# A change to a kernel

A Trainium2 kernel in raw Bass. Each change is traced through the code before it is run; then its result is given, and at the end why.

## The inputs

From the reference program:

~~~python
kernel_name = 'mk_seq_postln_d2_jaxref_r8_1ad02a'
~~~

The reference program's inputs, by name, type and shape:

~~~text
L0_attn_x: float32 [4, 512, 256]
L0_attn_Wq: float32 [256, 256]
L0_attn_Wk: float32 [256, 256]
L0_attn_Wv: float32 [256, 256]
L0_attn_Wo: float32 [256, 256]
L0_attn_Wb: float32 [256, 16]
L0_ffn_amp_w: float32 [256, 256]
L0_ffn_amp_b: float32 [256]
L0_ffn_ph_w: float32 [256, 256]
L0_ffn_ph_b: float32 [256]
L0_ffn_ent_w: float32 [2, 256, 1024]
L0_ffn_ent_b: float32 [2, 1024]
L0_ffn_ent_pw: float32 [2, 1024, 256]
L0_ffn_ent_pb: float32 [2, 256]
L0_ffn_path_w: float32 [2, 2, 256, 256]
L0_ffn_path_b: float32 [2, 2, 256]
L0_ffn_phase: float32 [2, 2, 256]
L0_ffn_ln3_g: float32 [2, 256]
L0_ffn_ln3_b: float32 [2, 256]
L0_ffn_ln4_g: float32 [2, 256]
L0_ffn_ln4_b: float32 [2, 256]
L1_attn_c_attn_w: float32 [288, 256]
L1_attn_c_attn_b: float32 [288]
L1_attn_c_proj_w: float32 [256, 256]
L1_attn_c_proj_b: float32 [256]
L1_ffn_Wg: float32 [256, 8]
L1_ffn_W: float32 [8, 256, 256]
L1_ffn_b: float32 [8, 256]
~~~

## The kernel

This version passes the check below. Parts that the changes do not touch are left out, as marked.

~~~python
from contextlib import ExitStack
import numpy as np
import concourse.bass as bass
from concourse import mybir
ALU = mybir.AluOpType
ACT = mybir.ActivationFunctionType
AX = mybir.AxisListType
F32 = mybir.dt.float32
BF16 = mybir.dt.bfloat16
P = 128
B, N, D, H = 4, 512, 256, 16
HD = D // H
KD = D // P
R = 32
NT = N // R
G4 = 4
NG = NT // G4
HG = H // 4
CH = 16
EPS_L2, EPS_LN = 1e-6, 1e-5
SCALE = HD ** -0.5
SLOT = 32
NGRP = B * HG
# ... lines 24 to 30 left out
    def sem(name):
        held.append(nc.alloc_semaphore(prefix + name))
        return held[-1]
    return sem
def bcast(ap, dims):
    return bass.AP(tensor=ap.tensor, offset=ap.offset, ap=[list(ap.ap[0])] + [list(d) for d in dims])
def rows_bcast(dram, offset, n):
    return bass.AP(tensor=dram.tensor, offset=dram.offset + offset, ap=[[0, P], [1, n]])
def phase_qkv(nc, g):
    with ExitStack() as ctx:
        sb = lambda n, s, d=F32: ctx.enter_context(nc.sbuf_tensor(n, s, d))
        sem = semaphores(nc, ctx, "")
        WC = 3 * D + H
        w = sb("l0_wqkvb", [P, KD, WC])
        xT = sb("l0_xT", [P, G4, KD, P])
        qk = g.QKR
        t1 = sb("rope_t1", [P, G4, 2 * D])
        t2 = sb("rope_t2", [P, G4, 2 * D])
        qp = sb("q_slot_rows", [P, G4, H, 32])
        QKT = [g.rows32k[:, 8 * 2 * D:].rearrange("p (x b i) -> p x b i", x=8, b=B), sb("q_kb_T", [P, 8, B, P])]
        cosT, sinT = sb("rope_cos", [P, NT, HD]), sb("rope_sin", [P, NT, HD])
        ss = sb("k_sumsq", [P, G4, H])
        ld_x, ld_w, ld_c = sem("x_loaded"), sem("w_loaded"), sem("consts_loaded")
# ... lines 54 to 62 stand in the diff
        block = ctx.enter_context(nc.Block())
        @block.sync
        def _(sp):
            for b in range(B):
                sp.dma_start(g.X[R * b:R * b + R, :, :], x_d[b].rearrange("(c i) d -> i c d", i=R)).then_inc(ld_x, 16)
            sp.dma_start(g.idf[:, :], g.ident_d).then_inc(ld_c, 16)
            sp.dma_start(cosT[:, :, :], g.cos_d).then_inc(ld_c, 16)
            sp.dma_start(sinT[:, :, :], g.sin_d).then_inc(ld_c, 16)
            for q in range(NG):
                sp.wait_ge(qt_sb, G4 * (q + 1))
                sp.wait_ge(kk_sb, 2 * G4 * (q + 1))
                for x, r0, n in [(0, 0, P)] + [(1, SLOT * j + HD, HD) for j in range(4)]:
                    sp.dma_start(g.heads_d[x, r0:r0 + n].rearrange("p (x b n) -> p (x b) n", x=HG, b=B)[:, :, q * P:(q + 1) * P],
# ... lines 76 to 92 stand in the diff
                    act.wait_ge(v_ps, c - G4 + 1)
                nc.scalar.copy(xT[:, c % G4, :, :], ps[:, c % 2, 0:KD * P].rearrange("p (k m) -> p k m", k=KD)).then_inc(xT_sb, 1)
            def rows(c):
                act.wait_ge(qk_ps, c + 1)
                if c >= 8 and c % G4 == 0:
                    act.wait_ge(kn_ok, c // G4 - 1)
                nc.scalar.copy(qk[:, c % 8, :], ps[:, 2 + c % 2, :]).then_inc(qk_sb, 1)
            def operands(c):
                q, o = c // G4, c % G4 * R
                act.wait_ge(op_ps, 2 * c + 2)
                nc.scalar.copy(g.KT[:, :, c, :], ps[:, 6, :].rearrange("p (g m) -> p g m", g=HG)).then_inc(kk_sb, 1)
                if q >= 2 and c % G4 == 0:
                    act.wait_ge(heads_st[q % 2], 16 * 5 * (q // 2))
                nc.scalar.copy(QKT[q % 2][:, 4:8, :, o:o + R], ps[:, 6, :].rearrange("p (x b i) -> p x b i", x=4, b=B)).then_inc(kk_sb, 1)
            for q in range(NG + 1):
                for j in range(G4):
                    if q < NG:
                        transposed(q * G4 + j)
                        rows(q * G4 + j)
                if q < NG:
# ... lines 113 to 121 left out
                if q < NG:
                    act.wait_ge(ss_ok, q + 1)
                    act.wait_ge(pad_ok, 3)
                    nc.scalar.activation(ss[:, :, :], ss[:, :, :], ACT.Sqrt, bias=g.eps[:, 1:2]).then_inc(rs_ok, 1)
        @block.vector
        def _(dve):
            nc.vector.memset(g.eps[:, 0:1], EPS_LN).then_inc(pad_ok, 1)
            nc.vector.memset(g.eps[:, 1:2], EPS_L2).then_inc(pad_ok, 1)
            nc.vector.memset(qp[:, :, :, :], 0.0).then_inc(pad_ok, 1)
# ... lines 131 to 134 left out
            def group(q):
# ... lines 136 to 143 left out
                else:
                    dve.wait_ge(rot_ok, 2 * q)
# ... lines 146 to 148 left out
                nc.vector.tensor_tensor(t1v, qv, cv, ALU.mult).then_inc(cos_ok, 1)
# ... lines 150 to 155 left out
                dve.wait_ge(sin_ok, 4 * (q + 1))
                dve.wait_ge(cos_ok, q + 1)
                nc.vector.tensor_tensor(qk[:, rs, D:], t1[:, :, D:], t2[:, :, D:], ALU.add).then_inc(rot_ok, 1)
                dve.wait_ge(rs_ok, 2 * q + 1)
                nc.vector.reciprocal(ss[:, :, :], ss[:, :, :]).then_inc(rs_ok, 1)
                dve.wait_ge(pad_ok, 3)
                if q:
                    dve.wait_ge(op_ps, 2 * q * G4 - 1)
                nc.vector.tensor_tensor(qp[:, :, :, HD:2 * HD], t1v[:, :, 0:H, :], t2[:, :, 0:D].rearrange("p c (h e) -> p c h e", e=HD), ALU.add).then_inc(rot_ok, 1)
            def q_operands(c):
                q, o = c // G4, c % G4 * R
                dve.wait_ge(op_ps, 2 * c + 1)
                if q >= 2 and c % G4 == 0:
                    dve.wait_ge(heads_st[q % 2], 16 * 5 * (q // 2))
                nc.vector.tensor_copy(QKT[q % 2][:, 0:4, :, o:o + R], ps[:, 7, :].rearrange("p (x b i) -> p x b i", x=4, b=B)).then_inc(qt_sb, 1)
            for q in range(NG + 1):
                if q < NG:
# ... lines 173 to 177 left out
                if q < NG:
                    group(q)
        @block.gpsimd
        def _(pool):
            def group(q):
# ... lines 183 to 187 left out
                if q:
                    pool.wait_ge(rot_ok, 2 * q)
                nc.gpsimd.tensor_tensor(t2[:, :, D:], qk[:, rs, D:], qk[:, rs, D:], ALU.mult).then_inc(sq_ok, 1)
                for h in (0, H):
                    if h:
                        pool.wait_ge(ss_ok, q + 1)
                    for lo, hi in ((0, 8), (8, 0)):
                        sv = bcast(sinT[:, gs, lo:lo + 8], [[HD, G4], [0, H], [1, 8]])
                        nc.gpsimd.tensor_tensor(t2v[:, :, h:h + H, lo:lo + 8], qv[:, :, h:h + H, hi:hi + 8], sv, ALU.mult).then_inc(sin_ok, 1)
                pool.wait_ge(rs_ok, 2 * q + 2)
                pool.wait_ge(rot_ok, 2 * q + 1)
# ... lines 199 to 204 left out
            for q in range(NG):
                group(q)
        @block.tensor
        def _(pe):
# ... lines 209 to 229 left out
            def operands(c):
                q, j = c // G4, c % G4
                def heads(n, src):
                    for x in range(HG):
                        last = nc.tensor.transpose(ps[:, 6 + n % 2, x * P:(x + 1) * P], src[:, 4 * x:4 * x + 4, :].rearrange("p h e -> p (h e)"), g.idf[:, :])
                    last.then_inc(op_ps, 1)
                pe.wait_ge(rot_ok, 2 * (q + 1))
# ... lines 237 to 251 left out
            for j in range(G4):
                operands((NG - 1) * G4 + j)
def phase_delta(nc, g):
    ps = g.ps
    UW = g.KT
    NV, NB2 = 3, 2 * NT
    with ExitStack() as both:
        sb = lambda n, s, d=F32: both.enter_context(nc.sbuf_tensor(n, s, d))
        VA = sb("v_new", [P, NV, H, 2 * HD])
        IS = sb("eye_and_state", [P, 2, B, 2, 2, HD])
        eye, minus, half = sb("slot_eye", [P, 2 * HD]), sb("slot_minus_one", [P, 2]), sb("half_rows", [P, 2])
        delta_blocks(nc, g, ps, UW, VA, IS, eye, minus, half)
        delta_scan(nc, g, ps, UW, VA, IS, minus, half, NV, NB2)
def delta_blocks(nc, g, ps, UW, VA, IS, eye, minus, half):
    with ExitStack() as ctx:
        sb = lambda n, s, d=F32: ctx.enter_context(nc.sbuf_tensor(n, s, d))
        sem = semaphores(nc, ctx, "")
        AT = g.AT
        L = sb("block_A", [P, CH, H, CH])
        T = sb("block_inv", [P, CH, H, CH])
        tmp = sb("update", [P, 64 * CH])
        bl, bh = sb("block_beta", [P, CH, H]), sb("block_beta_by_slot", [P, CH, H])
        ND, NQ = 3, NT // 4
        TD = [t.rearrange("p (c x h i) -> p c x h i", c=2, x=2 * B, h=H) for t in (g.rows32k[:, 0:2 * P * H], g.rows32k[:, 2 * P * H:4 * P * H],
# ... lines 276 to 282 left out
        block = ctx.enter_context(nc.Block())
        def diagonal(copy, c, b):
            r = slice(R * b, R * b + R)
            src = ps[r, 4 * (c % 2):4 * (c % 2) + 4, :].rearrange("p j (q m) -> p j q m", q=HG)[:, :, :, R * b:R * b + R].rearrange("p j q (f m) -> p j q f m", f=2)
            return copy(AT[r, c, :, :, :, :].rearrange("p f j q m -> p j q f m"), src)
        def uw_rows(copy, c):
            return copy(UW[:, :, c, :], ps[:, c % 4, :].rearrange("p (q m) -> p q m", q=HG))
        def load_blocks(eng, q, hf):
            eng.wait_ge(gram_st[q], 16)
            for b in range(B):
                p0 = 2 * NT * b + 8 * q + hf
                src = bass.AP(tensor=g.gram_d.tensor, offset=((R * b + CH * hf) * NT + 4 * q) * 2 * CH * H + hf * CH * H,
                              ap=[[2 * CH * H, 4], [NT * 2 * CH * H, CH], [1, CH * H]])
                eng.dma_start(L[p0:p0 + 7:2, :, :, :].rearrange("p j h i -> p j (h i)"), src).then_inc(l_ok, 16)
        def load_inverse(eng, n, hf):
            if n < ND:
                eng.wait_ge(td_zero, 1 if n < 2 else 2)
            else:
                eng.wait_ge(uw_ps, 2 * (n - ND) + 2)
            eng.wait_ge(inv_st, 16)
            for b in range(B):
                r0, p0 = R * b + CH * hf, 2 * NT * b + 4 * n + hf
                src = bass.AP(tensor=g.inv_d.tensor, offset=p0 * CH * CH * H, ap=[[CH * H, CH], [2 * CH * CH * H, 2], [1, CH * H]])
                eng.dma_start(TD[n % ND][r0:r0 + CH, :, 2 * b + hf, :, :].rearrange("p c h i -> p c (h i)"), src).then_inc(td_ld[n % ND], 16)
        @block.tensor
        def _(pe):
            for c in range(NT):
                if c >= 2:
                    for i in range(2):
                        pe.wait_ge(at_ok[i], 2 * (c - 1))
                for gq in range(HG):
                    for j in range(4):
                        kt = g.KT[SLOT * j:SLOT * j + HD, gq, c, :]
                        last = nc.tensor.matmul(ps[:, 4 * (c % 2) + j, gq * P:(gq + 1) * P], kt, kt, start=True, stop=True)
                last.then_inc(gram_ps, 1)
            for i in range(2):
                pe.wait_ge(at_ok[i], 2 * NT)
            for c in range(NT):
                n = c // 2
                if c % 2 == 0:
                    pe.wait_ge(td_ld[n % ND], 16 * 8 * (n // ND + 1))
                if c >= 4:
                    pe.wait_ge(uw_ok[c % 2], c // 2 - 1)
                for gq in range(HG):
                    for j in range(4):
                        last = nc.tensor.matmul(ps[SLOT * j:SLOT * j + SLOT, c % 4, gq * P:(gq + 1) * P], g.VK[:, c, 4 * gq + j, :],
                                                TD[n % ND][:, c % 2, :, HG * j + gq, :], start=True, stop=True)
# ... lines 330 to 335 stand in the diff
                    diagonal(nc.vector.tensor_copy, c, b).then_inc(at_ok[0], 1)
            dve.wait_ge(l_ok, 16 * 2 * B * NQ)
            dve.wait_ge(bh_ok, 1)
            for j in range(0, CH, 4):
                lj = L[:, j:j + 4, :, j + 1:].rearrange("p j h i -> p (j h) i")
                nc.vector.tensor_tensor(lj, lj, bcast(bh[:, j:j + 4, :], [[1, 4 * H], [0, CH - 1 - j]]), ALU.mult).then_inc(la_ok, 1)
            dve.wait_ge(t_init, CH + 1)
            for j in range(CH - 1):
                n_m, n_i = j + 1, CH - 1 - j
                t = bcast(tmp[:, :], [[H * n_i, n_m], [n_i, H], [1, n_i]])
                a = bcast(L[:, j, :, j + 1:], [[0, n_m], [CH, H], [1, n_i]])
                tj = bcast(T[:, 0:1, :, j:j + 1], [[H * CH, n_m], [CH, H], [0, n_i]])
                ti = T[:, 0:n_m, :, j + 1:]
                if j == 0:
                    dve.wait_ge(la_ok, CH // 4)
                if j:
                    dve.wait_ge(t_step, 2 * j)
                nc.vector.tensor_tensor(t, a, tj, ALU.mult).then_inc(t_step, 1)
                dve.wait_ge(t_step, 2 * j + 1)
                nc.vector.tensor_tensor(ti, ti, t, ALU.subtract).then_inc(t_step, 1)
            for c in range(0, NT, 2):
                dve.wait_ge(uw_ps, c + 1)
# ... lines 358 to 363 stand in the diff
                    diagonal(nc.scalar.copy, c, b).then_inc(at_ok[1], 1)
                if c % 4 == 3 and c > 3:
                    load_blocks(act, c // 4 - 1, 1)
            load_blocks(act, NQ - 1, 1)
            for n in range(ND):
                load_inverse(act, n, 1)
            for c in range(1, NT, 2):
                act.wait_ge(uw_ps, c + 1)
                uw_rows(nc.scalar.copy, c).then_inc(uw_ok[1], 1)
                if c // 2 + ND < NT // 2:
# ... lines 374 to 379 stand in the diff
                nc.gpsimd.memset(T[:, m, :, m], 1.0).then_inc(t_init, 1)
            pool.wait_ge(bl_ok, 16 * 2 * B)
            nc.gpsimd.tensor_copy(bh[:, :, :].rearrange("p i (j q) -> p i j q", j=4), bl[:, :, :].rearrange("p i (q j) -> p i j q", j=4)).then_inc(bh_ok, 1)
            nc.gpsimd.memset(VA[:, :, :, :], 1.0).then_inc(start_ok, 1)
            pool.wait_ge(ld, 48)
            for f in range(2):
                for q in range(2):
                    nc.gpsimd.tensor_copy(IS[:, f, :, :, q, :], bcast(eye[:, :], [[0, B], [HD, 2], [1, HD]])).then_inc(start_ok, 1)
            pool.wait_ge(l_ok, 16 * 2 * B * NQ)
            nc.gpsimd.memset(g.rows32k[:, :], 0.0).then_inc(td_zero, 1)
            pool.wait_ge(t_step, 2 * (CH - 1))
            nc.gpsimd.memset(L[:, :, :, :], 0.0).then_inc(td_zero, 1)
        @block.sync
        def _(sp):
            sp.wait_ge(g.beta_st, 16)
            for b in range(B):
                for hf in range(2):
                    src = bass.AP(tensor=g.beta_d.tensor, offset=(R * b + CH * hf) * NT * H, ap=[[H, NT], [NT * H, CH], [1, H]])
                    p0 = 2 * NT * b + hf
                    sp.dma_start(bl[p0:p0 + 2 * NT - 1:2, :, :], src).then_inc(bl_ok, 16)
            sp.dma_start(eye[:, :], g.chain_d[:, 0:2 * HD]).then_inc(ld, 16)
            sp.dma_start(minus[:, :], g.chain_d[:, 2 * HD:2 * HD + 2]).then_inc(ld, 16)
            sp.dma_start(half[:, :], g.chain_d[:, 2 * HD + 2:2 * HD + 4]).then_inc(ld, 16)
            for q in range(NQ):
                for i in range(2):
                    sp.wait_ge(at_ok[i], 8 * (q + 1))
                sp.dma_start(g.gram_d[:, 4 * q:4 * q + 4, :], AT[:, 4 * q:4 * q + 4, :, :, :, :].rearrange("p c f j q m -> p c (f j q m)")).then_inc(gram_st[q], 16)
                if q:
                    load_blocks(sp, q - 1, 0)
            load_blocks(sp, NQ - 1, 0)
            sp.wait_ge(t_step, 2 * (CH - 1))
            sp.dma_start(g.inv_d[:, :], T[:, :, :, :].rearrange("p m h i -> p (m h i)")).then_inc(inv_st, 16)
            for n in range(NT // 2):
                load_inverse(sp, n, 0)
            sp.wait_ge(ld, 48)
# ... lines 415 to 421 stand in the diff
        va_out = [sem(f"v_new_stored{i}") for i in range(NV)]
        block = ctx.enter_context(nc.Block())
        VO = 2 * 2 * HD
        @block.tensor
        def _(pe):
            for s in range(NB2):
                c = s // 2
                for f in range(2):
                    if s:
                        pe.wait_ge(is_ok[f], 2 * s)
                    for q in range(2):
                        for x in range(2):
                            for b in range(B):
# ... lines 435 to 437 left out
                if s + 1 < NB2:
                    for f in range(2):
                        pe.wait_ge(vn_ok[f], s + 1)
                        for q in range(2):
                            for x in range(2):
                                h0 = 4 * (2 * f + q) + 2 * x
                                for b in range(B):
# ... lines 445 to 449 left out
        def _(dve):
            for s in range(1, NB2):
                for f in range(2):
                    if s > 1:
                        dve.wait_ge(is_ok[f], 2 * s - 2)
                    dve.wait_ge(su_ps[f], s)
                    for j in range(2):
                        st = IS[:, f, :, j, :, :].rearrange("p b q e -> p b (q e)")
                        nc.vector.scalar_tensor_tensor(out=st, in0=ps[:, 4 * f:4 * f + 4, 2 * HD * j:2 * HD * (j + 1)], scalar=minus[:, j:j + 1], in1=st,
                                                       op0=ALU.mult, op1=ALU.add).then_inc(is_ok[f], 1)
        @block.scalar
        def _(act):
            for s in range(NB2):
                for f in range(2):
                    act.wait_ge(vn_ps[f], s + 1)
                    if s >= NV:
                        act.wait_ge(va_out[s % NV], 16 * B * (s // NV))
# ... lines 467 to 476 stand in the diff
            for s in range(NB2):
                c, hf = s // 2, s % 2
                for f in range(2):
                    sp.wait_ge(vn_ok[f], s + 1)
                for b in range(B):
                    i0, r0 = R * (c % 4) + CH * hf, R * b + CH * hf
                    sp.dma_start(g.VN[i0:i0 + CH, b, c // 4, :], VA[r0:r0 + CH, s % NV, :, :].rearrange("p h e -> p (h e)")).then_inc(va_out[s % NV], 16)
            for i in range(NV):
                sp.wait_ge(va_out[i], 16 * B * len(range(i, NB2, NV)))
            sp.wait_ge(mask_ld, 16)
KEYS = [[(0, 0)], [(1, 512), (3, 896)], [(2, 1024)]]
SPAN = [(0, 512), (512, 512), (1024, 256)]
ROWS = [[(3, 0)], [(1, 0)], [(1, 0)], [(3, 0)], [(2, 0), (0, 384)], [(2, 0), (0, 384)]]
UNITS = 6
PTW = 1280
PV_AT = {1: [(0, 0)], 2: [(1, 512)], 3: [(2, 1024)], 4: [(3, 896)]}
def row_units(G, k):
    n = (G + 1, k + 3) if k < 3 else (G + 2, k - 3)
    return [n] if 0 <= n[0] < NGRP else []
ROW_ORDER = []
for _G in range(-2, NGRP):
    for _k in range(UNITS):
        ROW_ORDER += row_units(_G, _k)
        if _k == 4 and 0 <= _G + 1 < NGRP:
            ROW_ORDER.append((_G + 1, UNITS))
# ... lines 502 to 509 stand in the diff
        sem = semaphores(nc, ctx, f"{name}_")
        ps = g.ps
        PT = sb("probs", [P, 2, 4, PTW])
        QM = sb("q_and_max", [P, 2, N])
        mx = sb("neg_max_rows", [P, 2, 4, P])
        junk = sb("masked_scores", [P, 2, 2, N], BF16)
        zero_ok, row_ps, row_ok = sem("max_rows_zeroed"), sem("score_rows_psum"), sem("row_unit_done")
        e_ps, x_ok, p_ok, pv_ok, ot_sb = (sem("scoresT_psum"), sem("exponentials"), sem("masked_probs"), sem("pv_done"), sem("out_group_sbuf"))
        block = ctx.enter_context(nc.Block())
        PV_BANK = 3
        def e_bank(G, u, i):
            return (2 * UNITS * G + 2 * u + i) % 3
# ... lines 522 to 524 left out
        def _(sp):
            if streamed:
                for b in range(g.NS, B):
                    sp.wait_ge(e_ps, 2 * UNITS * HG * (b - g.NS + 1))
                    load_heads(sp, g, b)
        @block.tensor
        def _(pe):
            def scoresT(G, u, i, part):
                b, gq, j = G // HG, G % HG, 2 * (u % 2) + i
# ... lines 534 to 537 left out
                    if u == 0 and i == 0:
                        pe.wait_ge(row_ok, ROW_AT[G, UNITS] + 1)
                kb, o = KEYS[u // 2][part]
                o -= SPAN[u // 2][0]
                w = N - kb * P
                r = slice(SLOT * j, SLOT * j + SLOT)
                mm = nc.tensor.matmul(ps[:, e_bank(G, u, i), o:o + w], KT(b, gq)[r, kb * P:(kb + 1) * P], QM[r, G % 2, kb * P:N], start=True, stop=True)
                if part == len(KEYS[u // 2]) - 1:
                    mm.then_inc(e_ps, 1)
            def rows(G, u, i, part):
                b, gq, j = G // HG, G % HG, 2 * (u % 2) + i
                if part == 0 and i == 0:
# ... lines 550 to 556 stand in the diff
                mm = nc.tensor.matmul(ps[:, row_bank(G, u, i), o:o + w], QT(b, gq)[r, t * P:(t + 1) * P], KT(b, gq)[r, 0:w], start=True, stop=True)
                if part == len(ROWS[u]) - 1 and i == 1:
                    mm.then_inc(row_ps, 1)
            def maxT(G):
                pe.wait_ge(row_ok, max(ROW_AT[G, UNITS] - 1, ROW_AT[G, UNITS - 1] + 1))
                for t in range(4):
                    last = nc.tensor.transpose(ps[:, row_bank(G, UNITS, 0), t * P:(t + 1) * P], mx[:, G % 2, t, :], g.idf[:, :])
                last.then_inc(row_ps, 1)
            def pv(G, kb, o):
                b, gq = G // HG, G % HG
                if kb == 0:
                    pe.wait_ge(p_ok, 2 * UNITS * (G + 1))
                    if G:
                        pe.wait_ge(ot_sb, G)
                w = N - kb * P
                for j in range(4):
                    last = nc.tensor.matmul(ps[SLOT * j:SLOT * j + SLOT, PV_BANK, kb * P:N], va(b, kb, 4 * gq + j), PT[:, G % 2, j, o:o + w], start=(kb == 0), stop=(kb == 3))
# ... lines 574 to 593 left out
        def _(dve):
            nc.vector.memset(mx[:, :, :, :], 0.0).then_inc(zero_ok, 1)
            dve.wait_ge(zero_ok, 1)
            for n, (G, u) in enumerate(ROW_ORDER):
                b, gq = G // HG, G % HG
                dve.wait_ge(row_ps, n + 1)
                if u < UNITS:
                    h0 = 2 * (u % 2)
                    for t, o in ROWS[u]:
                        w = (t + 1) * P
                        for i in range(2):
                            out = mx[:, G % 2, t, SLOT * (h0 + i) + max_row:SLOT * (h0 + i) + max_row + 1]
                            last = nc.vector.tensor_tensor_reduce(out=junk[:, ROW_AT[G, u] % 2, i, o:o + w], in0=ps[:, row_bank(G, u, i), o:o + w], in1=g.maskq[:, N - w:N], scale=-1.0,
                                                                  scalar=3.0e38, op0=ALU.add, op1=ALU.min, accum_out=out)
                    last.then_inc(row_ok, 1)
                else:
                    if G >= 2:
                        dve.wait_ge(e_ps, 2 * UNITS * (G - 1))
                    nc.vector.tensor_tensor(QM[:, G % 2, :], QT(b, gq), ps[:, row_bank(G, UNITS, 0), :], ALU.add).then_inc(row_ok, 1)
        @block.scalar
        def _(act):
            def out_group(G):
                b, gq = G // HG, G % HG
                act.wait_ge(pv_ok, G + 1)
                nc.scalar.copy(OT[:, gq, :, R * b:R * b + R], ps[:, PV_BANK, :].rearrange("p (c i) -> p c i", c=NT)).then_inc(ot_sb, 1)
            for G in range(NGRP):
                for u in range(UNITS):
                    for i in range(2):
                        act.wait_ge(e_ps, 2 * UNITS * G + 2 * u + i + 1)
                        if u == 0 and i == 0 and G >= 2:
                            act.wait_ge(pv_ok, G - 1)
                        o, w = SPAN[u // 2]
                        nc.scalar.activation(PT[:, G % 2, 2 * (u % 2) + i, o:o + w], ps[:, e_bank(G, u, i), 0:w], ACT.Exp, scale=SCALE).then_inc(x_ok, 1)
                    if u == 5 and G:
                        out_group(G - 1)
            out_group(NGRP - 1)
        @block.gpsimd
        def _(pool):
            for G in range(NGRP):
                for u in range(UNITS):
                    for part, (kb, o) in enumerate(KEYS[u // 2]):
                        if part == 0:
                            pool.wait_ge(x_ok, 2 * UNITS * G + 2 * u + 2)
                        d = PT[:, G % 2, 2 * (u % 2):2 * (u % 2) + 2, o:o + P]
                        last = nc.gpsimd.affine_select(out=d, in_=d, pattern=[[0, 2], [1, P]], compare_op=ALU.is_ge, fill=0.0, base=0, channel_multiplier=-1)
                    last.then_inc(p_ok, 2)
class LayerNorm:
    def __init__(self, nc, ctx, name, eps):
        self.nc = nc
        sb = lambda n, s: ctx.enter_context(nc.sbuf_tensor(f"{name}_{n}", s, F32))
        sem = semaphores(nc, ctx, f"{name}_")
# ... lines 645 to 677 left out
def phase_out_proj(nc, g, name, OT, load_w, bias):
    with ExitStack() as ctx:
        sb = lambda n, s, d=F32: ctx.enter_context(nc.sbuf_tensor(f"{name}_{n}", s, d))
        sem = semaphores(nc, ctx, f"{name}_")
        ps = g.ps
        rec = sb("inv_sum", [P, 2, H])
        on = sb("heads", [P, 2, D])
# ... lines 685 to 690 left out
        block = ctx.enter_context(nc.Block())
        @block.sync
        def _(sp):
            load_w(sp, w_ld)
        @block.tensor
        def _(pe):
            def rows(c):
                if c >= 2:
                    pe.wait_ge(on_ok, c - 1)
                for q in range(HG):
# ... lines 701 to 757 left out
        def _(act):
            for c in range(NT):
                act.wait_ge(t_ps, c + 1)
                if c >= 2:
                    act.wait_ge(y_ps, c - 1)
                nc.scalar.copy(onT[:, c % 2, :, :], ps[:, 2 + c % 2, 0:KD * P].rearrange("p (k m) -> p k m", k=KD)).then_inc(t_sb, 1)
                if c >= 3:
                    ln.std(act, c - 3)
            for c in range(NT - 3, NT):
                ln.std(act, c)
        @block.gpsimd
        def _(pool):
            if bias is not None:
                for c in range(NT):
                    nc.gpsimd.tensor_tensor(g.X[:, c, :], g.X[:, c, :], bias[:, :], ALU.add).then_inc(b_ok, 1)
def alloc_ffn_weights(nc, g, ctx):
    F4 = 4 * D
    sb = lambda n, s: ctx.enter_context(nc.sbuf_tensor(f"wt_{n}", s, F32))
# ... lines 776 to 796 left out
def phase_weights(nc, g):
    F4 = 4 * D
    KF = F4 // P
    with ExitStack() as ctx:
        sb = lambda n, s, d=F32: ctx.enter_context(nc.sbuf_tensor(f"wt_{n}", s, d))
        sem = semaphores(nc, ctx, f"wt_")
# ... lines 803 to 806 left out
        mod_st, sin_ok, tp, te, wp, we = (sem("modulation"), sem("sines"), sem("transposed"), sem("evacuated"), sem("product"), sem("product_out"))
        block = ctx.enter_context(nc.Block())
        @block.sync
        def _(sp):
            load_l1_qkv(sp, g)
        NLD = 8 + 6 + 10
        @block.vector
        def _(dve):
# ... lines 815 to 833 left out
            dve.wait_ge(sin_ok, 1)
# ... lines 835 to 850 left out
        def _(act):
            act.wait_ge(mod_st, 9)
            nc.scalar.activation(ph[:, :, :], ph[:, :, :], ACT.Sin).then_inc(sin_ok, 1)
            for i in range(2 * KF + 1):
                act.wait_ge(tp, i + 1)
                if i < 2 * KF:
                    l, k = i // KF, i % KF
                    nc.scalar.copy(ewT[:, l, k, :], ps[:, i % 4, 0:D]).then_inc(te, 1)
                else:
                    nc.scalar.copy(ebT[:, :], ps[:, i % 4, 0:2 * KF]).then_inc(te, 1)
# ... lines 861 to 884 left out
def phase_ffn(nc, g):
    with ExitStack() as ctx:
        sb = lambda n, s, d=F32: ctx.enter_context(nc.sbuf_tensor(f"ffn_{n}", s, d))
        sem = semaphores(nc, ctx, f"ffn_")
# ... lines 889 to 901 left out
        block = ctx.enter_context(nc.Block())
# ... lines 903 to 942 left out
        def _(act):
# ... lines 944 to 955 left out
            for q in range(NG):
# ... lines 957 to 961 left out
            for q in range(NG):
# ... lines 963 to 977 left out
        def _(dve):
# ... lines 979 to 982 left out
            for q in range(NG):
# ... lines 984 to 1021 left out
        def _(pool):
            for q in range(NG):
# ... lines 1024 to 1050 left out
def load_l1_qkv(sp, g):
# ... lines 1052 to 1060 left out
    for j in range(4):
        for x in range(HG + 1):
            o = HD * (4 * x + j) if x < HG else D
            sp.dma_start(g.qk_bias[SLOT * j:SLOT * j + HD, x:x + 1], bass.AP(tensor=cb.tensor, offset=o, ap=[[1, HD], [1, 1]])).then_inc(g.l1_ld, 16)
    sp.dma_start(g.v_bias[:, :], rows_bcast(cb, D + HD, HD)).then_inc(g.l1_ld, 16)
    sp.dma_start(g.cpb[:, :], rows_bcast(d["L1_attn_c_proj_b"], 0, D)).then_inc(g.l1_ld, 16)
L1_LOADS = 5 + 4 * (HG + 1) + 2
def phase_l1_qkv(nc, g):
    with ExitStack() as ctx:
        sb = lambda n, s, d=F32: ctx.enter_context(nc.sbuf_tensor(f"l1q_{n}", s, d))
        sem = semaphores(nc, ctx, f"l1q_")
        ps = g.ps
        ca, cp, vb = g.ca, g.cp, g.v_bias
        wq, wv = sb("c_attn_slotsT", [P, KD, HG + 1, 4, SLOT]), sb("c_attn_vT", [P, KD, HD])
        xT = sb("xT", [P, KD, B, N])
        ld = g.l1_ld
        pad_ok, w_ps, w_sb, t_ps, t_sb, q_ps, q_sb, v_ps, v_ok, one = (
            sem("slots_zeroed"), sem("wT_psum"), sem("wT_sbuf"), sem("xT_psum"), sem("xT_sbuf"), sem("qT_psum"), sem("qT_sbuf"), sem("v_psum"), sem("v_ok"), sem("ones"))
        block = ctx.enter_context(nc.Block())
        NU = (HG + 1) * B
        @block.tensor
        def _(pe):
# ... lines 1083 to 1099 left out
            for b in range(B):
# ... lines 1101 to 1105 left out
            for u in range(NU):
                b, x = u // (HG + 1), u % (HG + 1)
# ... lines 1108 to 1113 left out
        def _(act):
            act.wait_ge(pad_ok, 1)
            for j in range(5):
                act.wait_ge(w_ps, j + 1)
                src = ps[:, j % 2, 0:KD * P].rearrange("p (k m) -> p k m", k=KD)
                if j < 2:
                    nc.scalar.copy(wq[:, :, 2 * j:2 * j + 2, :, 0:HD].rearrange("p k x j e -> p k (x j) e"), src.rearrange("p k (h e) -> p k h e", e=HD)).then_inc(w_sb, 1)
                elif j == 2:
                    nc.scalar.copy(wq[:, :, HG, :, 0:HD], bass.AP(tensor=src.tensor, offset=src.offset, ap=[list(src.ap[0]), [P, KD], [0, 4], [1, HD]]))
                    nc.scalar.copy(wv[:, :, :], src[:, :, HD:2 * HD]).then_inc(w_sb, 2)
                else:
                    nc.scalar.copy(g.cpT[:, :, (j - 3) * P:(j - 2) * P], src).then_inc(w_sb, 1)
            for c in range(NT):
                act.wait_ge(t_ps, c + 1)
                nc.scalar.copy(xT[:, :, :, c * R:(c + 1) * R], ps[:, 2 + c % 2, 0:KD * P].rearrange("p (k b i) -> p k b i", k=KD, b=B)).then_inc(t_sb, 1)
            for u in range(NU):
                b, x = u // (HG + 1), u % (HG + 1)
                act.wait_ge(q_ps, u + 1)
                dst = g.QT1[:, x, b, :] if x < HG else g.KT1[:, b, :]
                nc.scalar.activation(dst, ps[:, 4 + u % 2, :], ACT.Identity, bias=g.qk_bias[:, x:x + 1]).then_inc(q_sb, 1)
        @block.vector
        def _(dve):
            nc.vector.memset(wq[:, :, :, :, :], 0.0).then_inc(pad_ok, 1)
            nc.vector.memset(g.VA1[:, :, :], 1.0).then_inc(one, 1)
            dve.wait_ge(one, 1)
            dve.wait_ge(v_ps, 1)
            nc.vector.tensor_tensor(g.VA1[:, :, 0:HD], ps[:, 6, 0:16 * HD].rearrange("p (t e) -> p t e", e=HD), bcast(vb[:, :], [[0, 16], [1, HD]]), ALU.add).then_inc(v_ok, 1)
def phase_moe(nc, g):
    with ExitStack() as ctx:
        sb = lambda n, s, d=F32: ctx.enter_context(nc.sbuf_tensor(f"moe_{n}", s, d))
        sem = semaphores(nc, ctx, f"moe_")
# ... lines 1145 to 1158 left out
        block = ctx.enter_context(nc.Block())
# ... lines 1160 to 1163 left out
        def _(sp):
            for c in range(NT):
                sp.wait_ge(ln.y_ok, c + 1)
                for b in range(B):
                    sp.dma_start(g.out[b, c * R:(c + 1) * R, :], g.X[R * b:R * b + R, c, :]).then_inc(st, 16)
            sp.wait_ge(st, 16 * B * NT)
        @block.tensor
        def _(pe):
# ... lines 1172 to 1202 left out
            for q in range(NG):
# ... lines 1204 to 1208 left out
            pe.wait_ge(ct_sb, NG)
# ... lines 1210 to 1214 left out
        def _(act):
            for c in range(NT):
                act.wait_ge(t_ps, c + 1)
                nc.scalar.copy(xT[:, c, :, :], ps[:, c % 2, 0:KD * P].rearrange("p (k m) -> p k m", k=KD)).then_inc(t_sb, 1)
            act.wait_ge(gt, 3)
            nc.scalar.activation(pr[:, :, :], lg[:, :, :], ACT.Exp).then_inc(ex_ok, 1)
            for q in range(NG):
                act.wait_ge(ct_ps, q + 1)
                nc.scalar.copy(cT[:, q * G4:(q + 1) * G4, :], ps[0:E, q % 2, :].rearrange("p (c m) -> p c m", c=G4)).then_inc(ct_sb, 1)
            for c in range(NT):
                ln.std(act, c)
        @block.gpsimd
        def _(pool):
            for e in range(E):
                nc.gpsimd.memset(order[:, e:e + 1], float(E - e)).then_inc(or_ok, 1)
# ... lines 1230 to 1272 left out
                add(c)
                ln.mean_var(dve, c)
                if c:
                    normalize(c - 1)
            normalize(NT - 1)
def program(nc, g, upto=99):
    with ExitStack() as ctx:
        sb = lambda n, s, d=F32: ctx.enter_context(nc.sbuf_tensor(n, s, d))
        g.ps = ctx.enter_context(nc.psum_tensor("psum", [P, 8, 512], F32))
        g.out_stored = ctx.enter_context(nc.semaphore("output_stored"))
        g.X = sb("x_rows", [P, NT, D])
        g.idf = sb("identity", [P, P])
# ... lines 1285 to 1292 stand in the diff
        g.AT = rows32k[:, :].rearrange("p (c f j q m) -> p c f j q m", c=NT, f=2, j=4, q=HG)
        g.VN = rows32k[:, :].rearrange("p (b k n) -> p b k n", b=B, k=4)
        with ExitStack() as c2:
            sb2 = lambda n, s, d=F32: c2.enter_context(nc.sbuf_tensor(n, s, d))
            g.VK = sb2("v_and_k_rows", [P, NT, H, 2 * HD])
            g.KBP = sb2("kb_slot_rows", [P, NT, H, SLOT])
            g.KT = sb2("kT", [P, HG, NT, P])
            g.beta = sb2("beta", [P, NT, H])
            phase_qkv(nc, g)
            if upto <= 1:
                return
            phase_delta(nc, g)
# ... lines 1305 to 1307 left out
        g.qk_bias, g.v_bias = sb("qk_bias", [P, HG + 1]), sb("v_bias", [P, HD])
        g.l1_ld, g.ffn_ld, g.phase_ld = (ctx.enter_context(nc.semaphore(n)) for n in ("l1_params_loaded", "ffn_params_loaded", "ffn_phase_loaded"))
        with ExitStack() as c2:
            OT = c2.enter_context(nc.sbuf_tensor("l0_heads_out", [P, HG, NT, P], F32))
            with g.ring:
                phase_attention(nc, g, "l0", OT, lambda b, gq: g.QS[:, b % g.NS, gq, :], lambda b, gq: g.KS[:, b % g.NS, gq, :], True, 0,
                                lambda b, kb, h: g.VN[:, b, kb, 32 * h:32 * h + 32])
            sb2 = lambda n, s, d=F32: c2.enter_context(nc.sbuf_tensor(n, s, d))
# ... lines 1316 to 1335 left out
        g.we_ld = ctx.enter_context(nc.semaphore("expert_weights_loaded"))
        with ExitStack() as c2:
            sb2 = lambda n, s, d=F32: c2.enter_context(nc.sbuf_tensor(n, s, d))
            OT = sb2("l1_heads_out", [P, HG, NT, P])
            g.cpT, g.VA1 = sb2("c_projT", [P, KD, D]), sb2("v1_rows", [P, B * 4, 2 * HD])
            with ExitStack() as c3:
                g.QT1 = c3.enter_context(nc.sbuf_tensor("l1_q_heads", [P, HG, B, N], F32, side="right"))
                g.KT1 = c3.enter_context(nc.sbuf_tensor("l1_k_heads", [P, B, N], F32, side="right"))
# ... lines 1344 to 1357 left out
def consts():
    low = np.float32(-3e38)
    q, k = np.arange(P)[:, None], np.arange(P)[None, :]
    slot, slot_head = np.arange(P)[:, None] % SLOT, np.arange(P)[:, None] // SLOT
    col, head = np.arange(2 * HD)[None, :] % HD, np.arange(2 * HD)[None, :] // HD
    inv = (1.0 / (np.float32(10000.0) ** (np.arange(0, HD, 2, dtype=np.float32) / np.float32(HD)))).astype(np.float32)
    th = (np.arange(N, dtype=np.float32)[:, None] * inv).astype(np.float32)
    cos, sin = np.cos(th), np.sin(th)
    lay = lambda a: np.ascontiguousarray(np.tile(a.reshape(NT, R, HD).transpose(1, 0, 2), (B, 1, 1)), dtype=np.float32)
    return {
        "ident": np.eye(P, dtype=np.float32),
        "maskq": np.concatenate([np.zeros((P, N - P), np.float32), np.where(k > q, low, np.float32(0))], 1),
        "chain": np.concatenate([np.where((slot < HD) & (slot_head % 2 == head) & (slot == col), 1, 0), np.where((slot_head % 2 == np.arange(2)[None, :]) & (slot >= HD), -1, 0),
                                 np.arange(P)[:, None] % R // CH == np.arange(2)[None, :]], 1).astype(np.float32),
        "ones": np.ones((1, N), np.float32),
        "slot_one": np.tile((np.arange(P)[:, None] % SLOT == HD) & (np.arange(HG + 1)[None, :] == HG), 1).astype(np.float32),
# ... lines 1374 to 1379 left out
def build(nc, arrays, upto=99):
# ... lines 1381 to 1384 left out
    g.ident_d, g.maskq_d, g.slot_one_d, g.chain_d, g.ones_d, g.cos_d, g.sin_d = (d[n] for n in ("ident", "maskq", "slot_one", "chain", "ones", "cos", "sin"))
    g.out = nc.dram_tensor("out_0_dram", (B, N, D), F32, kind="ExternalOutput").ap()
    scratch = lambda n, s, t: nc.dram_tensor(n, s, t, kind="Internal").ap()
    g.heads_d = scratch("heads_scratch", (2, P, HG * B * N), F32)
# ... lines 1389 to 1400 left out
~~~

## The check

Each version is built for the chip and then run in the instruction-level simulator with its race detector on. The run must end, and the outputs must be finite and agree with the reference within bounds. A version can fail by a data race, a semaphore race, a deadlock, NaN or inf, wrong values, a read of memory that it has not written, or a refusal by the build. The simulator fills memory that was never written with NaN and refuses most reads of bytes that still belong to an earlier tile.

## Change 1, to the kernel above

~~~diff
--- before.py
+++ after.py
@@ -54,9 +54,9 @@
         xT_ps, xT_sb = sem("xT_in_psum"), sem("xT_in_sbuf")
         qk_ps, v_ps, qk_sb, v_sb = sem("qk_in_psum"), sem("v_in_psum"), sem("qk_in_sbuf"), sem("v_in_sbuf")
         bexp, beta_ok = sem("beta_exp"), sem("beta_steps")
-        pad_ok, ones_st, cos_ok, sin_ok, rot_ok = sem("pads_filled"), sem("ones_rows_stored"), sem("cos_product"), sem("sin_product"), sem("rotated")
+        pad_ok, cos_ok, sin_ok, rot_ok = sem("pads_filled"), sem("cos_product"), sem("sin_product"), sem("rotated")
         sq_ok, ss_ok, rs_ok, kn_ok, kb_ok, kr_ok = (sem("k_squared"), sem("k_sums"), sem("k_rsqrt"), sem("kn_rows"), sem("kb_slot_rows"), sem("k_rows"))
-        heads_st = [sem(f"heads_stored{i}") for i in range(2)]
+        heads_st = g.heads_st
         op_ps, kk_sb, qt_sb = sem("operandT_psum"), sem("kT_and_kbT_sbuf"), sem("qT_sbuf")
         ps = g.ps
         x_d = g.x_in
@@ -76,17 +76,11 @@
                                  QKT[q % 2][r0:r0 + n, 4 * x:4 * x + 4, :, :].rearrange("p x b n -> p (x b) n")).then_inc(heads_st[q % 2], 16)
             sp.wait_ge(beta_ok, 2 * NG)
             sp.dma_start(g.beta_d, g.beta[:, :, :].rearrange("p c h -> p (c h)")).then_inc(g.beta_st, 16)
-            for i in range(2):
-                sp.wait_ge(heads_st[i], 16 * 5 * NG // 2)
-            sp.wait_ge(ones_st, 16 * 4)
         @block.scalar
         def _(act):
             for j, wd in enumerate((g.Wq, g.Wk, g.Wv)):
                 act.dma_start(w[:, :, j * D:(j + 1) * D], wd.rearrange("(k p) n -> p k n", p=P)).then_inc(ld_w, 16)
             act.dma_start(w[:, :, 3 * D:], g.Wb.rearrange("(k p) n -> p k n", p=P)).then_inc(ld_w, 16)
-            for j in range(4):
-                ones = bass.AP(tensor=g.ones_d.tensor, offset=0, ap=[[0, HD], [0, HG * B], [1, N]])
-                act.dma_start(g.heads_d[1, SLOT * j:SLOT * j + HD].rearrange("p (x n) -> p x n", n=N), ones).then_inc(ones_st, 16)
             def transposed(c):
                 act.wait_ge(xT_ps, c + 1)
                 if c >= G4:
@@ -330,6 +324,7 @@
                 last.then_inc(uw_ps, 1)
         @block.vector
         def _(dve):
+            dve.wait_ge(g.heads_st[0], 16 * 5 * NG // 2)
             for c in range(NT):
                 dve.wait_ge(gram_ps, c + 1)
                 for b in range(2):
@@ -358,6 +353,7 @@
                 uw_rows(nc.vector.tensor_copy, c).then_inc(uw_ok[0], 1)
         @block.scalar
         def _(act):
+            act.wait_ge(g.heads_st[0], 16 * 5 * NG // 2)
             for c in range(NT):
                 act.wait_ge(gram_ps, c + 1)
                 for b in range(2, B):
@@ -374,6 +370,8 @@
                     load_inverse(act, c // 2 + ND, 1)
         @block.gpsimd
         def _(pool):
+            for i in range(2):
+                pool.wait_ge(g.heads_st[i], 16 * 5 * NG // 2)
             nc.gpsimd.memset(T[:, :, :, :], 0.0).then_inc(t_init, 1)
             pool.wait_ge(t_init, 1)
             for m in range(CH):
@@ -415,7 +413,7 @@
 def delta_scan(nc, g, ps, UW, VA, IS, minus, half, NV, NB2):
     with ExitStack() as ctx:
         sem = semaphores(nc, ctx, "")
-        mask_ld = sem("mask_loaded")
+        mask_ld, ones_ok = sem("mask_loaded"), sem("ones_rows")
         g.maskq = g.forever.enter_context(nc.sbuf_tensor("mask_q_rows", [P, N], F32, side="right"))
         g.QS, g.KS = (g.ring.enter_context(nc.sbuf_tensor(n, [P, g.NS, HG, N], F32, side="right")) for n in ("q_heads", "kb_heads"))
         is_ok, vn_ps, vn_ok, su_ps = ([sem(f"{n}{f}") for f in range(2)] for n in ("eye_and_state", "v_new_psum", "v_new_rows", "state_psum"))
@@ -467,10 +465,15 @@
                     nc.scalar.activation(VA[:, s % NV, 8 * f:8 * f + 8, 0:HD].rearrange("p (q x j) e -> p q x j e", q=2, x=2),
                                          ps[:, 4 * f:4 * f + 2, VO:2 * VO].rearrange("p x (q j e) -> p q x j e", q=2, j=2), ACT.Copy,
                                          scale=half[:, s % 2:s % 2 + 1]).then_inc(vn_ok[f], 1)
-                if s == 24:
-                    load_heads(act, g, 0)
-            for b in range(1, g.NS):
-                load_heads(act, g, b)
+        @block.gpsimd
+        def _(pool):
+            nc.gpsimd.memset(g.KS[:, :, :, :], 1.0).then_inc(ones_ok, 1)
+            for i in range(2):
+                pool.wait_ge(g.heads_st[i], 16 * 5 * NG // 2)
+            pool.wait_ge(ones_ok, 1)
+            for b in range(g.NS):
+                pool.wait_ge(vn_ok[1], (25, NB2 - 1, NB2)[b])
+                load_heads(pool, g, b)
         @block.sync
         def _(sp):
             sp.dma_start(g.maskq[:, :], g.maskq_d).then_inc(mask_ld, 16)
@@ -502,8 +505,8 @@
 ROW_AT = {n: i for i, n in enumerate(ROW_ORDER)}
 def load_heads(eng, g, b):
     s = b % g.NS
-    for x, dst in ((0, g.QS), (1, g.KS)):
-        eng.dma_start(dst[:, s, :, :], g.heads_d[x].rearrange("p (x b n) -> p x b n", x=HG, b=B)[:, :, b, :]).then_inc(g.heads_ld[s], 16)
+    for x, dst, r0, n in [(0, g.QS, 0, P)] + [(1, g.KS, SLOT * j + HD, HD) for j in range(4)]:
+        eng.dma_start(dst[r0:r0 + n, s, :, :], g.heads_d[x, r0:r0 + n].rearrange("p (x b n) -> p x b n", x=HG, b=B)[:, :, b, :]).then_inc(g.heads_ld[b], 16)
 def phase_attention(nc, g, name, OT, QT, KT, streamed, max_row, va):
     with ExitStack() as ctx:
         sb = lambda n, s, d=F32: ctx.enter_context(nc.sbuf_tensor(f"{name}_{n}", s, d))
@@ -550,7 +553,7 @@
                     if ROW_AT[G, u] >= 2:
                         pe.wait_ge(row_ok, ROW_AT[G, u] - 1)
                     if streamed and u == 0 and gq == 0:
-                        pe.wait_ge(g.heads_ld[b % g.NS], 16 * 2 * (b // g.NS + 1))
+                        pe.wait_ge(g.heads_ld[b], 16 * 5)
                 t, o = ROWS[u][part]
                 w = (t + 1) * P
                 r = slice(SLOT * j, SLOT * j + SLOT)
@@ -1285,8 +1288,9 @@
         g.forever = ctx
         g.eps = sb("epsilons", [P, 2])
         g.NS = 3
+        g.heads_st = [ctx.enter_context(nc.semaphore(f"heads_stored{i}")) for i in range(2)]
         g.beta_st = ctx.enter_context(nc.semaphore("beta_stored"))
-        g.heads_ld = [ctx.enter_context(nc.semaphore(f"heads_loaded{i}")) for i in range(g.NS)]
+        g.heads_ld = [ctx.enter_context(nc.semaphore(f"heads_loaded{i}")) for i in range(B)]
         g.ring = ExitStack()
         rows32k = g.rows32k = sb("rows_32k", [P, NT * 2 * D])
         g.QKR = rows32k[:, :].rearrange("p (c n) -> p c n", c=NT)
~~~

### Trace

1. The diff, hunk by hunk:
 - `phase_qkv` semaphores: `ones_st` goes; `heads_st` becomes `g.heads_st`.
 - `phase_qkv` sync tail: the waits on `heads_st[0]`, `heads_st[1]` and `ones_st` go; so do the scalar engine's four DMAs of ones into `heads_d[1]`.
 - `delta_blocks`: vector and scalar wait for `heads_st[0]`; gpsimd waits for both.
 - `delta_scan`: `ones_ok` is new; the scalar engine's `load_heads` calls go; a gpsimd block fills `g.KS` with 1.0 and loads the heads.
 - `load_heads`: five DMAs per b instead of two, counted on `heads_ld[b]`.
 - `phase_attention`: the wait becomes `heads_ld[b]` at 80.
 - `program`: `heads_st` is allocated (2) and `heads_ld` has B = 4 entries.

2. Counts. NT = 16 and NG = 4. Groups q = 0, 2 post five DMAs of 16 each to `heads_st[0]`, and q = 1, 3 to `heads_st[1]`. Each ends at 160, and `16 * 5 * NG // 2` = 160. The inner waits, `16 * 5 * (q // 2)`, are 80 at q = 2, 3, when only the first group's five are outstanding on that semaphore. The new waits ask for the full final value. `g.heads_st` is assigned before `phase_qkv` is called.

3. Ones rows. Are rows 32j..32j+15 of KS still 1.0 without the DRAM copy? `memset(g.KS[:, :, :, :], 1.0)` covers all partitions and three slots; `pool.wait_ge(ones_ok, 1)` precedes the loads, which write rows 16–31, 48–63, 80–95 and 112–127 only. QS is loaded whole from `heads_d[0]`, whose 128 rows are all stored. The loaded KS rows are the ones that phase_qkv stored. b = 3 reuses slot 0 and leaves its ones alone. No unwritten DRAM is read.

4. Loads against uses. `(25, NB2 - 1, NB2)[b]` is 25, 31, 32; the scalar engine adds one to `vn_ok[1]` per s, ending at 32, so all three are reachable. Each b gives 5 × 16 = 80 on its own `heads_ld[b]`, the value that PE asks at `u == 0 and gq == 0`. The memset precedes the DMAs, and PE's wait carries both. For b = 3, sync waits for `e_ps` at 48: all scores of b = 0 are done, and through them PE's earlier wait for `heads_ld[0]`. The reuse of slot 0 closes. A plain fp32 memset and non-casting DMAs from gpsimd touch only SBUF and DRAM, so they are legal there.

5. Could KS on the right overlay live bytes at scan start? The left side before the delta tensors is X 16384, identity 512, eps 8, rows_32k 32768, VK, KBP and KT 32768 each, beta 1024: 149000 bytes. VA 6144, IS 2048 and the small three, 144, end at 157336, apart from padding. With about 208 KiB usable, mask 2048 and two rings of 24576 reach down to about 161,600. KS therefore covers former L and T bytes, whose users belong to the preceding block: the T store is waited through `inv_st`, and the last TD reads through `uw_ps`. The fit is unchanged by the diff.

6. What did the removed waits protect? The group DMAs read `QKT[0]`, in the upper half of rows_32k, and `QKT[1]`, the tensor `q_kb_T`, freed at the end of `phase_qkv`. AT in rows_32k is written by vector and scalar; their new waits for `heads_st[0]` cover that, and nothing else writes rows_32k before the later `td_zero` memset.

7. Who writes the freed `q_kb_T` bytes? Both phases allocate from the same base. In phase_qkv: w 2·784·4 = 6272, xT 4096 (to 10368), t1 8192 (18560), t2 8192 (26752), qp 8192 (34944), then `q_kb_T` 16384: bytes 34944 to 51328. In delta: VA and IS end at 8192, the small three at about 8336, L at 24720, T at 41104, tmp at 45200, `bl` at 46224, bh at 47248. T overlaps the old tensor, and tmp, bl and bh fall within it; padding of a few dozen bytes cannot move them out.

8. Writers in turn. T: gpsimd after both `heads_st` waits. tmp: vector after `t_init`, hence after gpsimd's waits. bh: gpsimd. `bl`: sync, `sp.dma_start(bl[p0:p0 + 2 * NT - 1:2, :, :], src).then_inc(bl_ok, 16)`, after only `sp.wait_ge(g.beta_st, 16)`. Sync has no `heads_st` wait in either phase now. eye, minus and half sit near 8192, over old xT bytes, clear of the tensor.

9. Does `beta_st` imply that the q = 3 stores have read `q_kb_T`? Sync issues those five DMAs, then the beta DMA, then waits for beta's completion. The Trainium skill's DMA page says that completion is not FIFO per issuing engine and names the completion semaphore as the ordering an author has. It also says that within one queue of one SDMA engine a later descriptor's completion means the earlier has finished reading. Beta, with 128 partitions, may use all 16 engines, so on silicon the reads may well be over. That is an order through ring behaviour, not through the stores' own semaphore. The first `bl` DMA (b = 0, hf = 0) writes partitions 0, 2, …, 30 at bytes 45200–46224, while the x = 0 store for q = 3 reads all 128 partitions of 34944–51328. Only `heads_st[1]` at 160 records those reads, and sync never waits for it; gpsimd's wait does not hold sync back. The block boundary is not shown to wait for DMAs.

10. Weighing. Counts, ones rows, slot reuse and AT all close. One pair stands open: the q = 3 store's read of `q_kb_T` against the `bl` write. A detector that honours the ring's read order would let it through; one that counts each DMA by its semaphore reports it. The forecast is a data race at the `bl` loads, with real doubt about that treatment.

Verdict before the run: it fails with a data race (chance of passing: 42 in 100).

### Result

The version passed the check.

## Why change 1 passed

A near version failed with a data race:

~~~text
RaceCondition: Single-core race (core 0)
WRITE(block_inv) without proper synchronization with prior op READ(q_kb_T) that updates heads_stored1 to 96, but this WRITE only waited on heads_stored1 >= 80. The prior op is SDMA packets on HWDGE queue of SP (qSPDynamicHW) engines 0,1,2,3,4,5,6,7,8,9,10,11,12,13,14,15 (#22 on engine 0).
Prior Instruction I-82 :  SP DMACopy wait:S[kT_and_kbT_sbuf]>=32 out=[dt.float32@heads_scratch_set+384:[[512, 2048], [1, 1], [1, 128]]] in=[dt.float32@q_kb_T_set:[[4096, 128], [128, 16], [1, 128]]] queue=qSPDynamicHW mode=Copy oob_is_err=True cce_op=AluOpType.bypass single_packet=False ant_dge_precooked=False  update:S[heads_stored1]+=16
[cut]
~~~

From that version to this one:

~~~diff
--- before.py
+++ after.py
@@ -325,4 +325,5 @@
         @block.vector
         def _(dve):
+            dve.wait_ge(g.heads_st[0], 16 * 5 * NG // 2)
             for c in range(NT):
                 dve.wait_ge(gram_ps, c + 1)
@@ -353,4 +354,5 @@
         @block.scalar
         def _(act):
+            act.wait_ge(g.heads_st[0], 16 * 5 * NG // 2)
             for c in range(NT):
                 act.wait_ge(gram_ps, c + 1)
@@ -369,4 +371,6 @@
         @block.gpsimd
         def _(pool):
+            for i in range(2):
+                pool.wait_ge(g.heads_st[i], 16 * 5 * NG // 2)
             nc.gpsimd.memset(T[:, :, :, :], 0.0).then_inc(t_init, 1)
             pool.wait_ge(t_init, 1)
@@ -503,5 +507,5 @@
     s = b % g.NS
     for x, dst, r0, n in [(0, g.QS, 0, P)] + [(1, g.KS, SLOT * j + HD, HD) for j in range(4)]:
-        eng.dma_start(dst[r0:r0 + n, s, :, :], g.heads_d[x, r0:r0 + n].rearrange("p (x b n) -> p x b n", x=HG, b=B)[:, :, b, :]).then_inc(g.heads_ld[s], 16)
+        eng.dma_start(dst[r0:r0 + n, s, :, :], g.heads_d[x, r0:r0 + n].rearrange("p (x b n) -> p x b n", x=HG, b=B)[:, :, b, :]).then_inc(g.heads_ld[b], 16)
 def phase_attention(nc, g, name, OT, QT, KT, streamed, max_row, va):
     with ExitStack() as ctx:
@@ -550,5 +554,5 @@
                         pe.wait_ge(row_ok, ROW_AT[G, u] - 1)
                     if streamed and u == 0 and gq == 0:
-                        pe.wait_ge(g.heads_ld[b % g.NS], 16 * 5 * (b // g.NS + 1))
+                        pe.wait_ge(g.heads_ld[b], 16 * 5)
                 t, o = ROWS[u][part]
                 w = (t + 1) * P
@@ -1287,5 +1291,5 @@
         g.heads_st = [ctx.enter_context(nc.semaphore(f"heads_stored{i}")) for i in range(2)]
         g.beta_st = ctx.enter_context(nc.semaphore("beta_stored"))
-        g.heads_ld = [ctx.enter_context(nc.semaphore(f"heads_loaded{i}")) for i in range(g.NS)]
+        g.heads_ld = [ctx.enter_context(nc.semaphore(f"heads_loaded{i}")) for i in range(B)]
         g.ring = ExitStack()
         rows32k = g.rows32k = sb("rows_32k", [P, NT * 2 * D])
~~~

The place most open to failure is the SBUF that `q_kb_T` leaves behind when `phase_qkv` no longer waits for its stores. By the printed shapes it held bytes 34944 to 51328 from the common base, and `block_inv` (T) takes 24720 to 41104.

Pool writes T first, with `nc.gpsimd.memset(T[:, :, :, :], 0.0)`. In this version `pool.wait_ge(g.heads_st[i], 16 * 5 * NG // 2)` stands before it, so Pool holds 160 on both semaphores.

The near version lacked that loop. Its message pairs WRITE(block_inv) with the read by I-82, the first q = 3 store (source `q_kb_T`, output offset 384 = 3 × 128), which raises `heads_stored1` from 80 to 96. Only 80 was known, the value asked before QKT[1] was refilled at q = 3.

The other write, `bl` at 45200 to 46224, is issued by sync after `sp.wait_ge(g.beta_st, 16)`. The beta store follows the q = 3 stores on SP's queue. The DMA page has a rule that fits: within one queue of one engine, a later descriptor's completion guarantees that earlier ones have finished reading. The bytes of `bl` lie in the half of `q_kb_T` that the four x = 1 stores read (43136 to 51328), not in I-82's half; whichever of the 16 engines those stores use, a 128-partition beta store likely uses all 16. That the detector accepts `bl` for this reason is likely, not stated.

On a chip. No chip run of this version is shown, and a pass in the simulator leaves that open.

The trace in hindsight. Step 9 went wrong. It cited the rule that a later descriptor's completion "means the earlier has finished reading", then set it aside as "ring behaviour, not through the stores' own semaphore". It assumed that a detector might want 160 on `heads_st[1]` from sync. The hazard is a write after a read, which that rule covers; the not-FIFO warning concerns engines the later DMA does not use. The printed shapes pointed that way: the beta store reads 128 partitions, hence k = 16 by the page's count if `beta_d`, whose shape is not printed, is laid out by partition as `delta_blocks` reads it, so every engine that read `q_kb_T` also serves beta, and `beta_st` at 16 needs all of them. Step 10 then forecast a race on the pair that this order covers. Step 9 also named the wrong store: the x = 0 store reads `QKT[1][:, 0:4]`, bytes 34944 to 43136 and not up to 51328, so the first `bl` DMA meets the first x = 1 store, which reads partitions 16 to 31 of 43136 to 51328.

Steps 7 and 8 had the byte ranges right and found the line that closes T, which is where the near version failed. The recount of the 149000 bytes, the 160 and the 80 agrees with the trace.

To carry over. When a store's completion wait is moved past the reuse of its source, check each new writer: a compute engine with no other wait that orders it behind the store needs the store's own semaphore, while a write issued after a later DMA of the same queue has completed is ordered behind the store's reads on the SDMA engines that both use.
